# A change to a kernel

A Trainium2 kernel in Tile for eight cores. Each change is traced through the code before it is run; then its result is given, and at the end why.

## The inputs

From the reference program:

~~~python
kernel_name = 'mk_macaron_d2_jaxref_r8_199578'
~~~

The reference program's inputs, by name, type and shape, before any split over the cores:

~~~text
L0_attn_x: bfloat16 [8, 512, 128]
L0_attn_Wq: bfloat16 [128, 128]
L0_attn_Wk: bfloat16 [128, 128]
L0_attn_Wv: bfloat16 [128, 128]
L0_attn_Wo: bfloat16 [128, 128]
L0_attn_gamma: bfloat16 [128]
L0_attn_beta: bfloat16 [128]
L0_ffn_U1: bfloat16 [128, 32]
L0_ffn_V1: bfloat16 [32, 512]
L0_ffn_b1: bfloat16 [512]
L0_ffn_U2: bfloat16 [512, 32]
L0_ffn_V2: bfloat16 [32, 128]
L0_ffn_b2: bfloat16 [128]
L1_attn_Wq: bfloat16 [256, 128]
L1_attn_Wk: bfloat16 [256, 128]
L1_attn_Wv: bfloat16 [1024, 128]
L1_attn_Wo: bfloat16 [128, 1024]
L1_ffn_router_w: bfloat16 [8, 128]
L1_ffn_router_bias: bfloat16 [8]
L1_ffn_sw1: bfloat16 [128, 256]
L1_ffn_sw3: bfloat16 [128, 256]
L1_ffn_sw2: bfloat16 [256, 128]
L1_ffn_ew1: bfloat16 [8, 128, 128]
L1_ffn_ew2: bfloat16 [8, 128, 128]
~~~

## The kernel

This version passes the check below. Parts that the changes do not touch are left out, as marked.

~~~python
import numpy as np
import ml_dtypes
import concourse.bass as bass
from concourse import mybir
BF = mybir.dt.bfloat16
F32 = mybir.dt.float32
AF = mybir.ActivationFunctionType
OP = mybir.AluOpType
AX = mybir.AxisListType
P = 128
def input_shard_spec():
    return {"L0_attn_x": (("core_a", "core_b", "hbm"), None, None)}
TAIL = {"V": 125.0, "A": 155.0, "T": 190.0, "G": 130.0, "D": 1900.0}
def dve(n, psum=False, mode=1, ptr=0):
    return ((62 if psum else 66) + n / mode) / 0.96 + 60 * ptr
def act(n, psum=True, ptr=0):
    return n / 1.2 + (51 if psum else 93) + 93 * ptr
def pe(*ns):
    return sum(max(27.0, n / 1.95) for n in ns)
class PS:
    def __init__(self, tag, shape, dt):
        self.tag, self.shape, self.dt, self.t = tag, shape, dt, None
    def __getitem__(self, k):
        return self.t[k]
def base(k):
    if isinstance(k, PS):
        return k
    if isinstance(k, tuple):
        for z in k:
            b = base(z)
            if b is not None:
                return b
    return None
class Op:
    __slots__ = ("eng", "dur", "fn", "r", "w", "preds", "succs", "n", "prio", "end", "ndep", "tab", "bias")
class Sched:
    def __init__(self, slots, alloc):
        self.ops = []
        self.keep = []
        self.lastw, self.readers = {}, {}
        self.slots = slots
        self.alloc = alloc
        self.free = {e: 0.0 for e in TAIL}
        self.done = {}
        self.tab = None
        self.slot_free = {t: [0.0] * n for t, n in slots.items()}
        self.ps_left = {}
    def key(self, k):
        if isinstance(k, (PS, str, int)):
            return k
        if isinstance(k, tuple):
            return tuple(self.key(z) for z in k)
        self.keep.append(k)
        return ("id", id(k))
    def op(self, eng, dur, fn, r=(), w=(), tab=None, bias=0.0):
        o = Op()
        o.eng, o.dur, o.fn, o.tab, o.bias = eng, dur, fn, tab, bias
        o.r, o.w = [self.key(k) for k in r], [self.key(k) for k in w]
        o.preds, o.succs, o.n, o.end = set(), [], len(self.ops), None
        for k in o.r:
            if k in self.lastw:
                o.preds.add(self.lastw[k])
        for k in o.w:
            if k in self.lastw:
                o.preds.add(self.lastw[k])
            for q in self.readers.get(k, ()):
                o.preds.add(q)
        o.preds.discard(o)
        for k in o.r:
            self.readers.setdefault(k, []).append(o)
        for k in o.w:
            self.lastw[k] = o
            self.readers[k] = []
        for k in {base(z) for z in o.r + o.w} - {None}:
            self.ps_left[k] = self.ps_left.get(k, 0) + 1
        self.ops.append(o)
        return o
    @staticmethod
    def _tail(p, e):
        if p.eng == e == "T":
            return 0.0
        return TAIL["V" if p.eng == "VA" else p.eng]
    def run(self):
        ops = [o for o in self.ops if o.end is None]
        for o in ops:
            o.succs = []
        for o in ops:
            for p in o.preds:
                if p.end is None:
                    p.succs.append(o)
        for o in reversed(ops):
            o.prio = o.dur if not isinstance(o.dur, dict) else min(o.dur.values())
            o.prio += max((s.prio + self._tail(o, s.eng) for s in o.succs), default=0.0)
        for o in ops:
            o.ndep = sum(1 for p in o.preds if p.end is None)
        ready = [o for o in ops if o.ndep == 0]
        left = len(ops)
        while left:
            best = None
            cands = []
            for o in ready:
                engs = o.dur if isinstance(o.dur, dict) else {o.eng: o.dur}
                for e, d in engs.items():
                    t = 0.0
                    for p in o.preds:
                        t = max(t, p.end + self._tail(p, e))
                    k = next((b for b in map(base, o.w) if b is not None and b.t is None), None)
                    if k is not None:
                        fr = self.slot_free[k.tag]
                        if not fr:
                            continue
                        t = max(t, min(fr))
                    d2 = d
                    if e == "A" and o.tab is not None and self.tab is not None and self.tab not in o.tab:
                        t = max(t, self.free[e] + 1283)
                    s = max(t, self.free[e])
                    cands.append((s, o, e, d2))
            if not cands:
                raise RuntimeError("scheduler is stuck")
            smin = min(c[0] for c in cands)
            win = [c for c in cands if c[0] <= smin + 40]
            s, o, e, d = max(win, key=lambda c: (c[1].prio + c[1].bias - (200 if c[2] != "V" and isinstance(c[1].dur, dict) else 0), -c[1].n))
            for k in map(base, o.w):
                if k is not None and k.t is None:
                    fr = self.slot_free[k.tag]
                    fr.remove(min(fr))
                    k.t = self.alloc(k)
            if o.tab is not None and e == "A":
                if self.tab is None or self.tab not in o.tab:
                    self.tab = o.tab[0]
            o.fn(e) if isinstance(o.dur, dict) else o.fn()
            o.eng = e
            o.end = s + d
            self.free[e] = o.end
            for k in {base(z) for z in o.r + o.w} - {None}:
                self.ps_left[k] -= 1
                if self.ps_left[k] == 0:
                    self.slot_free[k.tag].append(o.end + TAIL[e])
            ready.remove(o)
            left -= 1
            for q in o.succs:
                q.ndep -= 1
                if q.ndep == 0:
                    ready.append(q)
def kernel(tc, ins, outs):
    from contextlib import ExitStack
    with ExitStack() as st:
        _body(tc, ins, outs, st)
def _body(tc, ins, outs, st):
    nc = tc.nc
    out = outs[0]
    cst = st.enter_context(tc.sbuf_pool(name="cst", bufs=1))
    slots = {"big": 2, "s": 4, "pt": 8, "qx": 5, "hh": 3, "hg": 3, "y": 3, "yT": 3, "fh": 4, "fsq": 2, "fu": 2, "ft": 2}
    pools = {t: st.enter_context((tc.psum_pool if t in ("big", "s") else tc.sbuf_pool)(name="p" + t, bufs=n)) for t, n in slots.items()}
    cnt = [0]
    def alloc(k):
        cnt[0] += 1
        return pools[k.tag].tile(k.shape, k.dt, name=f"{k.tag}{cnt[0]}", tag=k.tag)
    S = Sched(slots, alloc)
    op = S.op
    def sb(shape, dt=BF, name="t"):
        cnt[0] += 1
        return cst.tile(shape, dt, name=f"{name}_{cnt[0]}")
    mm = nc.tensor.matmul
    V, A, G = nc.vector, nc.scalar, nc.gpsimd
    def dma(dst, src, ns=100.0):
        op("D", ns, lambda: nc.sync.dma_start(out=dst[:] if not isinstance(dst, bass.AP) else dst, in_=src), w=[dst])
    def const_bf(arr, name, ns):
        t = nc.inline_tensor(np.ascontiguousarray(arr.astype(ml_dtypes.bfloat16)), name=name)
        s = sb(list(arr.shape), BF, name)
        dma(s, t[:], ns)
        return s
    def load(name, shape, ap, ns=100.0):
        t = sb(shape, BF, "w_" + name)
        dma(t, ap, ns)
        return t
    def memset(t, ap, val, ns=150.0, key=None):
        op("G", ns, lambda: G.memset(ap, val), w=[key if key is not None else t])
    x0 = []
    for i in range(4):
        x0.append(load(f"x{i}", [P, P], ins["L0_attn_x"][0, i * P:(i + 1) * P, :], 180))
    ident_np = np.eye(P, dtype=np.float32)
    triu_np = np.triu(np.ones((P, P), np.float32))
    hm0 = np.zeros((P, 16, P), np.float32)
    hm1 = np.zeros((P, 8, P), np.float32)
    for p in range(P):
        hm0[p, p // 8, :] = 1.0
        hm1[p, p // 16, :] = 1.0
    ident_t = const_bf(ident_np, "cid", 180)
    ident = ident_t[:]
    U1 = load("U1", [P, 32], ins["L0_ffn_U1"][:, :])
# ... lines 192 to 208 left out
    memset(gb, gb[:], 0.0, 240)
    op("D", 60, lambda: nc.sync.dma_start(out=gb[0:1, 0, :], in_=ins["L0_attn_gamma"].rearrange("(o d) -> o d", o=1)), w=[gb])
    op("D", 60, lambda: nc.sync.dma_start(out=gb[0:1, 1, :], in_=ins["L0_attn_beta"].rearrange("(o d) -> o d", o=1)), w=[gb])
    hm0s = const_bf(hm0, "hm0", 1450)
    rw = load("rw", [8, P], ins["L1_ffn_router_w"][:, :])
    rb = load("rb", [P, 8], ins["L1_ffn_router_bias"].rearrange("(o d) -> o d", o=1).broadcast_to([P, 8]))
    sw1 = load("sw1", [P, 256], ins["L1_ffn_sw1"][:, :], 180)
# ... lines 216 to 220 left out
    W1k = load("W1k", [P, 2, P], ins["L1_attn_Wk"].rearrange("(c p) d -> p c d", p=P), 360)
    W1v = load("W1v", [P, 8, P], ins["L1_attn_Wv"].rearrange("(c p) d -> p c d", p=P), 1450)
    W1o = load("W1o", [P, 8, P], ins["L1_attn_Wo"].rearrange("d (c p) -> d c p", p=P), 800)
    hm1s = const_bf(hm1, "hm1", 720)
    triu16_t = const_bf(16.0 * triu_np, "ctr", 180)
    triu16 = triu16_t[:]
    def tr(dst_ps, src):
        nc.tensor.transpose(dst_ps, src, ident[: src.shape[0], : src.shape[0]])
    def copy(dst, dkey, src, skey, n, psum=True, mode=1, bias=0.0):
        def f(e):
            d = dst() if callable(dst) else dst
            if e == "V":
                V.tensor_copy(d, src())
            else:
                A.copy(d, src())
        op("VA", {"V": dve(n, psum, mode), "A": act(n, psum)}, f, r=[skey], w=[dkey], bias=bias)
    ln_n = [0]
    def layernorm(x, xkey, dst, dkey):
        k = ln_n[0]
        ln_n[0] += 1
        mv, rs = sb([P, 2], F32, "mv"), sb([P, 1], F32, "rs")
        op("V", dve(P), lambda: V.bn_stats(bst[:, k, 0:6], x), r=[xkey, "bst"], w=[("bst", k)])
        op("V", 80, lambda: V.bn_aggr(mv[:], bst[:, k, :]), r=[("bst", k)], w=[mv])
        op("G", 505, lambda: G.tensor_tensor(rs[:], mv[:, 1:2], nhalf[:], op=OP.pow), r=[mv, nhalf], w=[rs])
        op("V", dve(P, ptr=1) - 10, lambda: V.tensor_scalar(dst, x, mv[:, 0:1], rs[:], op0=OP.subtract, op1=OP.mult),
           r=[xkey, mv, rs], w=[dkey])
    def ln_T(x, xkey):
        xn = sb([P, P], BF, "xn")
        layernorm(x, xkey, xn[:], xn)
        ps = PS("s", [P, P], BF)
        op("T", pe(P), lambda: tr(ps[:], xn[:]), r=[xn, ident_t], w=[ps])
        xT = sb([P, P], BF, "xT")
        copy(xT[:], xT, lambda: ps[:], ps, P, True, 2)
        return xT
# ... lines 255 to 263 left out
    def f_u2():
        for c in range(4):
            tr(pu2[:, c, :], U2[:, c, :])
# ... lines 267 to 275 left out
    op("V", dve(512, True), lambda: V.tensor_scalar(FW2[:], pw2[:], 0.5, None, op0=OP.mult), r=[pw2], w=[FW2])
    FW2h = sb([P, 4, P])
    op("G", 900, lambda: G.tensor_scalar(FW2h[:], FW2[:], 0.5, None, op0=OP.mult), r=[FW2], w=[FW2h])
    b2h = sb([P, P])
    op("G", 492, lambda: G.tensor_scalar(b2h[:], b2r[:], 0.5, None, op0=OP.mult), r=[b2r], w=[b2h])
    GT, GE, EX = "gelu_tanh", "gelu", "exp"
    fence = {}
    def ffn0_tile(x, xkey, native, tab_fence_out):
        xT = ln_T(x, xkey)
        ps = PS("s", [P, 4, P], F32)
        def f1():
            for c in range(4):
                mm(ps[:, c, :], FW1[:, c * P:(c + 1) * P], xT[:], start=True, stop=False)
                mm(ps[:, c, :], b1r[:, c * P:(c + 1) * P], onesb[:], start=False, stop=True)
        op("T", pe(*[P] * 8), f1, r=[xT, FW1, b1r, onesb], w=[ps])
        h = PS("fh", [P, 4, P], BF)
        if native:
            op("A", act(512), lambda: A.activation(h[:], ps[:], AF.Gelu_apprx_tanh), r=[ps], w=[h] + tab_fence_out, tab=(GT,))
        else:
            sq, u, t = PS("fsq", [P, 512], BF), PS("fu", [P, 512], F32), PS("ft", [P, 512], BF)
            flat = lambda: ps[:].rearrange("p a b -> p (a b)")
            op("A", act(512), lambda: A.activation(sq[:], flat(), AF.Square), r=[ps], w=[sq])
            op("V", dve(512), lambda: V.scalar_tensor_tensor(u[:], sq[:], 1.0 / 0.044715, flat(), op0=OP.add, op1=OP.mult), r=[sq, ps], w=[u])
            op("A", act(512, False), lambda: A.activation(t[:], u[:], AF.Tanh, scale=0.044715 * float(np.sqrt(2.0 / np.pi))),
               r=[u], w=[t], tab=(EX, GE, GT))
            op("V", dve(512), lambda: V.scalar_tensor_tensor(h[:].rearrange("p a b -> p (a b)"), t[:], 1.0, flat(), op0=OP.add, op1=OP.mult),
               r=[t, ps], w=[h])
        fw2 = FW2 if native else FW2h
        po = PS("s", [P, P], F32)
        def f2():
            for c in range(4):
                mm(po[:], h[:, c, :], fw2[:, c, :], start=(c == 0), stop=False)
            mm(po[:], onesb[:], b2h[:], start=False, stop=True)
        op("T", pe(*[P] * 5), f2, r=[h, fw2, b2h, onesb], w=[po])
        xo = sb([P, P], F32, "x")
        op("V", dve(P), lambda: V.tensor_tensor(xo[:], po[:], x, op=OP.add), r=[po, xkey], w=[xo])
        return xo
    x1 = [ffn0_tile(x0[i][:], x0[i], True, [("g0", i)]) for i in range(4)]
    w4 = sb([P, 4, P])
    pw = PS("s", [P, 4, P], BF)
    def f_w4():
        for c, w in enumerate(qkvo):
            tr(pw[:, c, :], w[:])
# ... lines 319 to 328 left out
    op("G", 400, lambda: G.tensor_copy(betb[:], gT[:, 1:2].broadcast_to([P, P])), r=[gT], w=[betb])
    WoG = sb([P, P])
    op("G", 574, lambda: G.tensor_scalar(WoG[:], w4[:, 3, :], gT[:, 0:1], None, op0=OP.mult), r=[w4, gT], w=[WoG])
# ... lines 332 to 334 left out
    copy(bWo[:], bWo, lambda: psb[:], psb, P)
    va = [sb([P, 16, 9], BF, "va0") for _ in range(4)]
    kT = [sb([P, P], BF, "kT") for _ in range(4)]
    qx = [PS("qx", [P, 16, P], BF) for _ in range(4)]
    xb = [sb([P, P], F32, "xb") for _ in range(4)]
    for i in range(4):
        memset(va[i], va[i][:, :, 8:9], 1.0, 60, key=(va[i], 1))
    mx = sb([P, 32], BF, "mx")
    def qkv0(i):
        xT = ln_T(x1[i][:], x1[i])
        pq = PS("s", [P, 3, P], F32)
        def f():
            mm(pq[:, 0, :], w4[:, 0, :], xT[:], start=True, stop=True)
            mm(pq[:, 1, :], w4[:, 1, :], xT[:], start=True, stop=True)
            mm(pq[:, 2, :], xT[:], w4[:, 2, :], start=True, stop=True)
        op("T", pe(P, P, P), f, r=[xT, w4], w=[pq])
        sq = sb([P, 2, P], BF, "sq")
        op("A", act(256), lambda: A.activation(sq[:], pq[:, 0:2, :], AF.Square), r=[pq], w=[sq])
        pn = PS("s", [P, 32], F32)
        def fn():
            for c in range(2):
                mm(pn[:, 16 * c:16 * c + 16], sq[:, c, :], hm0s[:, :, 0], start=True, stop=True)
        op("T", pe(16, 16), fn, r=[sq, hm0s], w=[pn])
        if i == 0:
            op("V", dve(32), lambda: V.tensor_copy(mx[:], pn[:]), r=[pn], w=["mx"])
        else:
            op("V", dve(32), lambda: V.tensor_tensor(mx[:], mx[:], pn[:], op=OP.max), r=[pn, "mx"], w=["mx"])
        q = sb([P, P], BF, "q")
        copy(q[:], q, lambda: pq[:, 0, :], pq, P)
        copy(kT[i][:], kT[i], lambda: pq[:, 1, :], pq, P)
        op("V", dve(2048, mode=2), lambda: V.tensor_tensor(qx[i][:], q[:, None, :].broadcast_to([P, 16, P]), hm0s[:], op=OP.mult),
           r=[q, hm0s], w=[qx[i]])
        copy(va[i][:, :, 0:8], (va[i], 0), lambda: pq[:, 2, :].rearrange("p (d h) -> p h d", h=16), pq, P)
        op("G", 409, lambda: G.tensor_tensor(xb[i][:], x1[i][:], bWo[:], op=OP.add), r=[x1[i], bWo], w=[xb[i]])
# ... lines 369 to 371 left out
    SAFE = 0.0
    mx2, mprod = sb([16, 2], F32, "mx2"), sb([16, 1], BF, "mprod")
    bnd, safe = sb([1, 1], F32, "bnd"), sb([1, 1], mybir.dt.int32, "safe")
# ... lines 375 to 379 left out
    op("V", dve(256), lambda: V.tensor_reduce(mx2[:], pt1[:], axis=AX.X, op=OP.max), r=[pt1], w=[mx2])
    op("V", 75, lambda: V.tensor_tensor(mprod[:], mx2[:, 0:1], mx2[:, 1:2], op=OP.mult), r=[mx2], w=[mprod])
    op("T", 200, lambda: tr(pt2[:], mprod[:]), r=[mprod, ident_t], w=[pt2])
    op("V", 90, lambda: V.tensor_reduce(bnd[:], pt2[:], axis=AX.X, op=OP.max), r=[pt2], w=[bnd])
    op("V", 75, lambda: V.tensor_scalar(safe[:], bnd[:], (SAFE / sc) ** 2, None, op0=OP.is_le), r=[bnd], w=[safe])
    osb = [sb([P, 16, 8], F32, "o") for i in range(4)]
    x2 = [sb([P, P], F32, "x") for i in range(4)]
    def attn0(i):
        o = osb[i]
        av = PS("s", [P, 16, 9], F32)
        for g in range(4):
            pT = PS("pt", [P, 4, 512], BF)
            for j0 in range(0, i + 1, 2):
                m = min(2, i + 1 - j0)
                sps = PS("big", [P, 2, 512], F32)
                def f(sps=sps, m=m, j0=j0, g=g):
                    for jj in range(m):
                        mm(sps[:, jj, :], kT[j0 + jj][:], qx[i][:, 4 * g:4 * g + 4, :].rearrange("p r t -> p (r t)"),
                           start=True, stop=True)
                op("T", pe(*[512] * m), f, r=[kT[j0 + jj] for jj in range(m)] + [qx[i]], w=[sps])
                op("A", act(512 * m), lambda pT=pT, sps=sps, j0=j0, m=m: A.activation(pT[:, j0:j0 + m, :], sps[:, :m, :], AF.Exp, scale=sc),
                   r=[sps] + [("g0", k) for k in range(4)], w=[(pT, j0)] + ([("pd", pT)] if j0 + m == i + 1 else []) + [("ex", i, g, j0)],
                   tab=(EX,))
            dg = lambda pT=pT: pT[:, i, :].rearrange("p (r t) -> p r t", r=4)
            op("G", 579, lambda dg=dg: G.affine_select(dg(), dg(), pattern=[[0, 4], [1, P]], compare_op=OP.is_ge, fill=0.0,
                                                       base=0, channel_multiplier=-1), w=[("pd", pT)])
            def fa(pT=pT, g=g):
                for r in range(4):
                    h = 4 * g + r
                    for j in range(i + 1):
                        mm(av[:, h, :], pT[:, j, r * P:(r + 1) * P], va[j][:, h, :], start=(j == 0), stop=(j == i))
            op("T", 28 * 4 * (i + 1), fa,
               r=[(pT, j0) for j0 in range(0, i + 1, 2)] + [("pd", pT)] + [(va[j], z) for j in range(i + 1) for z in (0, 1)], w=[av])
        rec = sb([P, 16, 1], F32, "rec")
        op("V", 165, lambda: V.reciprocal(rec[:], av[:, :, 8:9]), r=[av], w=[rec])
        op("V", dve(P), lambda: V.tensor_tensor(o[:], av[:, :, 0:8], rec[:].broadcast_to([P, 16, 8]), op=OP.mult), r=[av, rec], w=[o])
    NEAR = 2
    xkeep, fb = [], {}
    def true_max_attention():
        f = lambda shape, dt, n: cst.tile(shape, dt, name="fb_" + n)
        scr, pb, pTs = f([P, 512], F32, "scr"), f([P, 512], BF, "pb"), f([P, 4, P], BF, "pT")
        m1, r1 = f([P, 1], F32, "m1"), f([P, 1], F32, "r1")
        of, xn = [f([P, 16, 8], F32, f"o{i}") for i in range(4)], f([P, P], BF, "xn")
        st6, mv, rs = f([P, 9], F32, "st"), f([P, 2], F32, "mv"), f([P, 1], F32, "rs")
        xT = f([P, P], BF, "xT")
        pst = lambda tag, shape, dt: alloc(PS(tag, shape, dt))
        G.memset(st6[:, 6:8], 0.0)
        G.memset(st6[:, 8:9], 128e-5)
        with tc.For_i(0, 16) as hd:
            for i in range(4):
                n = (i + 1) * P
                ps = pst("s", [P, 512], F32)
                for j in range(i + 1):
                    mm(ps[:, j * P:(j + 1) * P], qx[i][:, bass.ds(hd, 1), :].rearrange("p o t -> p (o t)"), kT[j][:], start=True, stop=True)
                V.tensor_copy(scr[:, :n], ps[:, :n])
                G.affine_select(scr[:, n - P:n], scr[:, n - P:n], pattern=[[-1, P]], compare_op=OP.is_ge, fill=-3.0e38,
                                base=0, channel_multiplier=1)
                V.tensor_reduce(m1[:], scr[:, :n], axis=AX.X, op=OP.max)
                V.tensor_scalar(scr[:, :n], scr[:, :n], m1[:], None, op0=OP.subtract)
                A.activation(pb[:, :n], scr[:, :n], AF.Exp, scale=sc)
                pt = pst("s", [P, 4, P], BF)
                for j in range(i + 1):
                    tr(pt[:, j, :], pb[:, j * P:(j + 1) * P])
                V.tensor_copy(pTs[:, :i + 1, :], pt[:, :i + 1, :])
                pa = pst("s", [P, 9], F32)
                for j in range(i + 1):
                    mm(pa[:], pTs[:, j, :], va[j][:, bass.ds(hd, 1), :].rearrange("p o d -> p (o d)"), start=(j == 0), stop=(j == i))
                V.reciprocal(r1[:], pa[:, 8:9])
                V.tensor_scalar(of[i][:, bass.ds(hd, 1), :].rearrange("p o d -> p (o d)"), pa[:, 0:8], r1[:], None, op0=OP.mult)
        for i in range(4):
            ov = of[i][:].rearrange("p h d -> p (h d)")
            V.bn_stats(st6[:, 0:6], ov)
            V.bn_aggr(mv[:], st6[:])
            G.tensor_tensor(rs[:], mv[:, 1:2], nhalf[:], op=OP.pow)
            V.tensor_scalar(xn[:], ov, mv[:, 0:1], rs[:], op0=OP.subtract, op1=OP.mult)
            pt = pst("s", [P, P], BF)
            tr(pt[:], xn[:])
            V.tensor_copy(xT[:], pt[:])
            yp = pst("s", [P, P], F32)
            mm(yp[:], xT[:], WoG[:], start=True, stop=True)
            V.tensor_tensor(xb[i][:], yp[:], xb[i][:], op=OP.add)
        G.memset(WoG[:], 0.0)
        for i in range(4):
            if i < NEAR:
                G.memset(osb[i][:], 0.0)
            else:
                G.memset(qx[i][:], 0.0)
    def post0(i):
        o = osb[i]
        oT = ln_T(o[:].rearrange("p h d -> p (h d)"), o)
        yp = PS("s", [P, P], F32)
        op("T", pe(P), lambda: mm(yp[:], oT[:], WoG[:], start=True, stop=True), r=[oT, WoG], w=[yp])
        xo = x2[i]
        op("V", dve(P), lambda: V.tensor_tensor(xo[:], yp[:], xb[i][:], op=OP.add), r=[yp, xb[i]], w=[xo])
    for i in range(NEAR):
        attn0(i)
    with tc.manual_schedule():
        S.run()
    flag = nc.values_load(safe[:], min_val=0, max_val=1, skip_runtime_bounds_check_because="is_le yields 0 or 1")
    with tc.If(flag == 0, preferred_fallthrough_block=False):
        true_max_attention()
    for i in range(NEAR, 4):
        attn0(i)
    for i in range(4):
        post0(i)
    exps = [("ex", i, g, j0) for i in range(4) for g in range(4) for j0 in range(0, i + 1, 2)]
    x3 = [ffn0_tile(x2[i][:], x2[i], False, []) for i in range(4)]
    def wT(src, n, name):
        dst = sb([P, n, P], BF, name)
        keys = []
        for a in range(0, n, 4):
            m = min(4, n - a)
            ps = PS("s", [P, 4, P], BF)
            def f(ps=ps, a=a, m=m):
                for c in range(m):
                    tr(ps[:, c, :], src[:, a + c, :])
            op("T", pe(*[P] * m), f, r=[src, ident_t], w=[ps])
            copy(dst[:, a:a + m, :], (dst, a), lambda ps=ps, m=m: ps[:, :m, :], ps, P * m, True, 2)
            keys.append((dst, a))
        return dst, keys
# ... lines 500 to 504 left out
    op("G", 200, lambda: G.tensor_scalar(rb2[:], rb[:], 2.0, None, op0=OP.mult), r=[rb], w=[rb2])
# ... lines 506 to 510 left out
        xT = ln_T(x, xkey)
# ... lines 512 to 514 left out
        def f():
            for k in range(2):
                mm(pa[:, k * P:(k + 1) * P], sw1[:, k * P:(k + 1) * P], xT[:], start=True, stop=True)
            for k in range(2):
                mm(pa[:, (2 + k) * P:(3 + k) * P], sw3[:, k * P:(k + 1) * P], xT[:], start=True, stop=True)
# ... lines 520 to 523 left out
        op("V", 70, lambda: V.tensor_scalar(s2[:], th8[:], 1.0, None, op0=OP.add), r=[th8], w=[s2])
        op("V", 75, lambda: V.scalar_tensor_tensor(sel2[:], th8[:], 1.0, rb2[:], op0=OP.add, op1=OP.add), r=[th8, rb2], w=[sel2])
        op("V", 77, lambda: V.max(m8[:], sel2[:]), r=[sel2], w=[m8])
        sm, den = sb([P, 8], F32), sb([P, 1], F32)
        op("V", 200, lambda: V.scalar_tensor_tensor(sm[:], sel2[:], m8[:, 1:2], s2[:], op0=OP.is_ge, op1=OP.mult, accum_out=den[:]),
           r=[sel2, m8, s2], w=[sm, den])
        d2, hf, rr, gm = sb([P, 1], F32), sb([P, 1], F32), sb([P, 1], F32), sb([P, 8], F32)
        op("V", 70, lambda: V.tensor_scalar(d2[:], den[:], 2e-9, None, op0=OP.add), r=[den], w=[d2])
        op("V", 70, lambda: V.tensor_scalar(hf[:], den[:], 2e-9, 0.5, op0=OP.is_le, op1=OP.mult), r=[den], w=[hf])
        op("V", 75, lambda: V.reciprocal(rr[:], d2[:]), r=[d2], w=[rr])
        op("V", 195, lambda: V.tensor_scalar(gm[:], sel2[:], m8[:, 1:2], hf[:], op0=OP.is_ge, op1=OP.mult), r=[sel2, m8, hf], w=[gm])
        g = sb([P, 8], BF, "g")
        op("V", 140, lambda: V.scalar_tensor_tensor(g[:], sm[:], rr[:], gm[:], op0=OP.mult, op1=OP.max), r=[sm, rr, gm], w=[g])
# ... lines 537 to 539 left out
        op("V", dve(256), lambda: V.scalar_tensor_tensor(si[:], th[:], 1.0, pa[:, 0:2 * P], op0=OP.add, op1=OP.mult), r=[th, pa], w=[si])
        op("V", dve(256), lambda: V.scalar_tensor_tensor(sh[:].rearrange("p a b -> p (a b)"), si[:], 0.5, pa[:, 2 * P:4 * P], op0=OP.mult, op1=OP.mult),
           r=[si, pa], w=[sh])
# ... lines 543 to 548 left out
        hh, hg = PS("hh", [P, 8, P], BF), PS("hg", [P, 8, P], BF)
# ... lines 550 to 554 left out
        op("V", dve(1024), lambda: V.tensor_tensor(hg[:], pg[:], hh[:], op=OP.mult), r=[pg, hh], w=[hg])
# ... lines 556 to 562 left out
        op("V", dve(P), lambda: V.scalar_tensor_tensor(xo, po[:], 0.5, x, op0=OP.mult, op1=OP.add), r=[po, xkey], w=[xokey])
    x4 = []
    for i in range(4):
        xo = sb([P, P], F32, "x")
        moe_tile(x3[i][:], x3[i], xo[:], xo, exps)
        x4.append(xo)
    qx1 = [PS("qx", [P, 16, P], BF) for _ in range(4)]
    kT1 = [sb([P, 2, P], BF, "kT1") for _ in range(4)]
    va1 = [sb([P, 16, 65], BF, "va1") for _ in range(4)]
    for i in range(4):
        memset(va1[i], va1[i][:, :, 64:65], 1.0, 60, key=(va1[i], 2))
    def qkv1(i):
        xT = ln_T(x4[i][:], x4[i])
        pq = PS("s", [P, 4, P], F32)
        def f():
            for c in range(2):
                mm(pq[:, c, :], W1qT[:, c, :], xT[:], start=True, stop=True)
                mm(pq[:, 2 + c, :], W1kT[:, c, :], xT[:], start=True, stop=True)
        op("T", pe(*[P] * 4), f, r=[xT] + kq + kk, w=[pq])
        q = sb([P, 2, P], BF, "q1")
        copy(q[:], q, lambda: pq[:, 0:2, :], pq, 256)
        copy(kT1[i][:], kT1[i], lambda: pq[:, 2:4, :], pq, 256)
        for c in range(2):
            op("V", dve(1024, mode=2),
               lambda c=c: V.tensor_tensor(qx1[i][:, 8 * c:8 * c + 8, :], q[:, c, None, :].broadcast_to([P, 8, P]), hm1s[:], op=OP.mult),
               r=[q, hm1s], w=[(qx1[i], c)])
        for c in range(2):
            vps = PS("s", [P, 512], F32)
            op("T", pe(512), lambda c=c, vps=vps: mm(vps[:], xT[:], W1vT[:, 4 * c:4 * c + 4, :].rearrange("p a b -> p (a b)"),
                                                     start=True, stop=True), r=[xT] + kv, w=[vps])
            copy(va1[i][:, 8 * c:8 * c + 8, 0:64], (va1[i], c), lambda vps=vps: vps[:].rearrange("p (h e) -> p h e", e=64), vps, 512)
    for i in range(4):
        qkv1(i)
    x5 = []
    def attn1(i):
        y = PS("y", [P, 16, 64], BF)
        for g in range(4):
            c = g // 2
            pT = PS("pt", [P, 4, 512], BF)
            for j0 in range(0, i + 1, 2):
                m = min(2, i + 1 - j0)
                sps = PS("big", [P, 2, 512], F32)
                def f(sps=sps, m=m, j0=j0, g=g, c=c):
                    for jj in range(m):
                        mm(sps[:, jj, :], kT1[j0 + jj][:, c, :],
                           qx1[i][:, 4 * g:4 * g + 4, :].rearrange("p r t -> p (r t)"), start=True, stop=True)
                op("T", pe(*[512] * m), f, r=[kT1[j0 + jj] for jj in range(m)] + [(qx1[i], c)], w=[sps])
                op("A", act(512 * m), lambda pT=pT, sps=sps, j0=j0, m=m: A.activation(pT[:, j0:j0 + m, :], sps[:, :m, :], AF.Square, bias=4.0),
                   r=[sps], w=[(pT, j0)] + ([("pd", pT)] if j0 + m == i + 1 else []))
            dg = lambda pT=pT: pT[:, i, :].rearrange("p (r t) -> p r t", r=4)
# ... lines 613 to 629 left out
            op("V", 69, lambda av=av, rec=rec: V.tensor_scalar(rec[:], av[:, :, 64:65], 32e-12, None, op0=OP.add), r=[av], w=[rec])
            op("V", 94, lambda rec=rec, rec2=rec2: V.reciprocal(rec2[:], rec[:]), r=[rec], w=[rec2])
            op("V", dve(256), lambda av=av, rec2=rec2, g=g: V.tensor_tensor(
                y[:, 4 * g:4 * g + 4, :], av[:, :, 0:64], rec2[:].broadcast_to([P, 4, 64]), op=OP.mult), r=[av, rec2], w=[(y, g)])
        yf = lambda: y[:].rearrange("p h e -> p (h e)")
        yT = PS("yT", [P, 8, P], BF)
# ... lines 636 to 648 left out
        op("V", dve(P), lambda: V.tensor_tensor(xo[:], yp[:], x4[i][:], op=OP.add), r=[yp, x4[i]], w=[xo])
# ... lines 650 to 653 left out
    every = [sb([P, 8, P], BF, "every") for i in range(4)]
    with tc.collective(replica_groups=[list(range(8))], shared_outs=[e[:] for e in every], sems=4) as cc:
        for i in range(4):
            moe_tile(x5[i][:], x5[i], mine[i][:], mine[i], [])
            op("G", 100, lambda i=i: cc.remote_dma_broadcast_einops(every[i][:], mine[i][:], remote_sem=cc.sems[i], repeat="R p f -> S p R f"),
               r=[mine[i]], w=[("sent", i)])
        with tc.manual_schedule():
            S.run()
        for i in range(4):
            cc.wait_inc(cc.sems[i], 16, acquire=[every[i][:]])
            nc.sync.dma_start(out=out[:, i * P:(i + 1) * P, :].rearrange("r p d -> p r d"), in_=every[i][:])
~~~

## The check

Each version is built for the chip and then run in the instruction-level simulator with its race detector on. The run must end, and the outputs must be finite and agree with the reference within bounds. A version can fail by a data race, a semaphore race, a deadlock, NaN or inf, wrong values, a read of memory that it has not written, or a refusal by the build. The simulator fills memory that was never written with NaN and refuses most reads of bytes that still belong to an earlier tile. Tile gives a tile its slot at its first write; tiles of one tag take their slots in the order in which the code first writes them, while other ready work may be reordered; a deadlock over slots is found when the kernel is built.

## Change 1, to the kernel above

~~~diff
--- before.py
+++ after.py
@@ -32,7 +32,9 @@
                 return b
     return None
 class Op:
-    __slots__ = ("eng", "dur", "fn", "r", "w", "preds", "succs", "n", "prio", "end", "ndep", "tab", "bias")
+    __slots__ = ("engs", "fn", "r", "w", "preds", "succs", "n", "prio", "end", "ndep", "tab", "phase", "ctx", "out",
+                 "names", "bases", "wb", "first", "eng", "start")
+BIAS = {}
 class Sched:
     def __init__(self, slots, alloc):
         self.ops = []
@@ -40,11 +42,8 @@
         self.lastw, self.readers = {}, {}
         self.slots = slots
         self.alloc = alloc
-        self.free = {e: 0.0 for e in TAIL}
-        self.done = {}
-        self.tab = None
-        self.slot_free = {t: [0.0] * n for t, n in slots.items()}
-        self.ps_left = {}
+        self.phase = 0
+        self.ctx = None
     def key(self, k):
         if isinstance(k, (PS, str, int)):
             return k
@@ -52,11 +51,13 @@
             return tuple(self.key(z) for z in k)
         self.keep.append(k)
         return ("id", id(k))
-    def op(self, eng, dur, fn, r=(), w=(), tab=None, bias=0.0):
+    def op(self, eng, dur, fn, r=(), w=(), tab=None):
         o = Op()
-        o.eng, o.dur, o.fn, o.tab, o.bias = eng, dur, fn, tab, bias
+        o.engs = list(dur.items()) if isinstance(dur, dict) else [(eng, dur)]
+        o.fn, o.tab, o.phase, o.ctx = fn, tab, self.phase, self.ctx
+        o.out = isinstance(dur, dict)
         o.r, o.w = [self.key(k) for k in r], [self.key(k) for k in w]
-        o.preds, o.succs, o.n, o.end = set(), [], len(self.ops), None
+        o.preds, o.succs, o.n = set(), [], len(self.ops)
         for k in o.r:
             if k in self.lastw:
                 o.preds.add(self.lastw[k])
@@ -71,77 +72,104 @@
         for k in o.w:
             self.lastw[k] = o
             self.readers[k] = []
-        for k in {base(z) for z in o.r + o.w} - {None}:
-            self.ps_left[k] = self.ps_left.get(k, 0) + 1
+        o.bases = {base(z) for z in o.r + o.w} - {None}
         self.ops.append(o)
         return o
-    @staticmethod
-    def _tail(p, e):
-        if p.eng == e == "T":
-            return 0.0
-        return TAIL["V" if p.eng == "VA" else p.eng]
-    def run(self):
-        ops = [o for o in self.ops if o.end is None]
-        for o in ops:
+    def prepare(self):
+        for o in self.ops:
+            o.wb = {base(z) for z in o.w} - {None}
+        for o in self.ops:
             o.succs = []
-        for o in ops:
+        for o in self.ops:
             for p in o.preds:
-                if p.end is None:
-                    p.succs.append(o)
-        for o in reversed(ops):
-            o.prio = o.dur if not isinstance(o.dur, dict) else min(o.dur.values())
-            o.prio += max((s.prio + self._tail(o, s.eng) for s in o.succs), default=0.0)
-        for o in ops:
-            o.ndep = sum(1 for p in o.preds if p.end is None)
-        ready = [o for o in ops if o.ndep == 0]
-        left = len(ops)
-        while left:
-            best = None
-            cands = []
-            for o in ready:
-                engs = o.dur if isinstance(o.dur, dict) else {o.eng: o.dur}
-                for e, d in engs.items():
-                    t = 0.0
-                    for p in o.preds:
-                        t = max(t, p.end + self._tail(p, e))
-                    k = next((b for b in map(base, o.w) if b is not None and b.t is None), None)
-                    if k is not None:
-                        fr = self.slot_free[k.tag]
+                p.succs.append(o)
+        for o in reversed(self.ops):
+            o.prio = min(d for e, d in o.engs)
+            o.prio += max((s.prio + (0.0 if o.engs[0][0] == s.engs[0][0] == "T" else TAIL[o.engs[0][0]]) for s in o.succs), default=0.0)
+    def plan(self, bias=None):
+        bias = BIAS if bias is None else bias
+        free = {e: 0.0 for e in TAIL}
+        tab = None
+        slot_free = {t: [0.0] * n for t, n in self.slots.items()}
+        left = {}
+        for o in self.ops:
+            o.end = None
+            o.ndep = len(o.preds)
+            for b in o.bases:
+                left[b] = left.get(b, 0) + 1
+        pr = {o: o.prio + bias.get(o.ctx, 0.0) for o in self.ops}
+        order, placed = [], set()
+        for phase in range(1 + max(o.phase for o in self.ops)):
+            ready = [[o, None] for o in self.ops if o.phase == phase and o.ndep == 0]
+            todo = sum(1 for o in self.ops if o.phase == phase)
+            if phase:
+                for e in "VATG":
+                    free[e] += 450.0
+            while todo:
+                cands = []
+                smin = 1e18
+                for it in ready:
+                    o = it[0]
+                    if it[1] is None:
+                        it[1] = {}
+                        for e, d in o.engs:
+                            t = 0.0
+                            for p in o.preds:
+                                x = p.end + (0.0 if p.eng == e == "T" else TAIL[p.eng])
+                                if x > t:
+                                    t = x
+                            it[1][e] = t
+                    sl = 0.0
+                    if o.wb and not o.wb <= placed:
+                        k = next(k for k in o.wb if k not in placed)
+                        fr = slot_free[k.tag]
                         if not fr:
                             continue
-                        t = max(t, min(fr))
-                    d2 = d
-                    if e == "A" and o.tab is not None and self.tab is not None and self.tab not in o.tab:
-                        t = max(t, self.free[e] + 1283)
-                    s = max(t, self.free[e])
-                    cands.append((s, o, e, d2))
-            if not cands:
-                raise RuntimeError("scheduler is stuck")
-            smin = min(c[0] for c in cands)
-            win = [c for c in cands if c[0] <= smin + 40]
-            s, o, e, d = max(win, key=lambda c: (c[1].prio + c[1].bias - (200 if c[2] != "V" and isinstance(c[1].dur, dict) else 0), -c[1].n))
-            for k in map(base, o.w):
-                if k is not None and k.t is None:
-                    fr = self.slot_free[k.tag]
+                        sl = min(fr)
+                    for e, d in o.engs:
+                        t = max(it[1][e], sl, free[e])
+                        if e == "A" and o.tab is not None and tab not in o.tab:
+                            t = max(t, free[e] + 1283)
+                        if t < smin:
+                            smin = t
+                        cands.append((t, o, e, d, it))
+                if not cands:
+                    raise RuntimeError("scheduler is stuck")
+                best = None
+                for c in cands:
+                    if c[0] <= smin + 40:
+                        v = pr[c[1]] - (200 if c[1].out and c[2] != c[1].engs[0][0] else 0)
+                        if best is None or v > best[0]:
+                            best = (v, c)
+                s, o, e, d, it = best[1]
+                o.first = [k for k in o.wb if k not in placed]
+                placed.update(o.first)
+                for k in o.first:
+                    fr = slot_free[k.tag]
                     fr.remove(min(fr))
-                    k.t = self.alloc(k)
-            if o.tab is not None and e == "A":
-                if self.tab is None or self.tab not in o.tab:
-                    self.tab = o.tab[0]
-            o.fn(e) if isinstance(o.dur, dict) else o.fn()
-            o.eng = e
-            o.end = s + d
-            self.free[e] = o.end
-            for k in {base(z) for z in o.r + o.w} - {None}:
-                self.ps_left[k] -= 1
-                if self.ps_left[k] == 0:
-                    self.slot_free[k.tag].append(o.end + TAIL[e])
-            ready.remove(o)
-            left -= 1
-            for q in o.succs:
-                q.ndep -= 1
-                if q.ndep == 0:
-                    ready.append(q)
+                if o.tab is not None and e == "A" and tab not in o.tab:
+                    tab = o.tab[0]
+                o.eng, o.start, o.end = e, s, s + d
+                free[e] = o.end
+                for k in o.bases:
+                    left[k] -= 1
+                    if left[k] == 0:
+                        slot_free[k.tag].append(o.end + TAIL[e])
+                order.append(o)
+                ready.remove(it)
+                todo -= 1
+                for q in o.succs:
+                    q.ndep -= 1
+                    if q.ndep == 0 and q.phase == phase:
+                        ready.append([q, None])
+        return order, max(o.end for o in self.ops)
+    def emit(self, order, phase):
+        for o in order:
+            if o.phase != phase:
+                continue
+            for k in o.first:
+                k.t = self.alloc(k)
+            o.names = o.fn(o.eng) if o.out else o.fn()
 def kernel(tc, ins, outs):
     from contextlib import ExitStack
     with ExitStack() as st:
@@ -150,7 +178,7 @@
     nc = tc.nc
     out = outs[0]
     cst = st.enter_context(tc.sbuf_pool(name="cst", bufs=1))
-    slots = {"big": 2, "s": 4, "pt": 8, "qx": 5, "hh": 3, "hg": 3, "y": 3, "yT": 3, "fh": 4, "fsq": 2, "fu": 2, "ft": 2}
+    slots = {"big": 2, "s": 4, "pt": 8, "hh": 3, "hg": 3, "y": 3, "yT": 3, "fh": 4, "fsq": 2, "fu": 2, "ft": 2}
     pools = {t: st.enter_context((tc.psum_pool if t in ("big", "s") else tc.sbuf_pool)(name="p" + t, bufs=n)) for t, n in slots.items()}
     cnt = [0]
     def alloc(k):
@@ -181,11 +209,13 @@
         x0.append(load(f"x{i}", [P, P], ins["L0_attn_x"][0, i * P:(i + 1) * P, :], 180))
     ident_np = np.eye(P, dtype=np.float32)
     triu_np = np.triu(np.ones((P, P), np.float32))
-    hm0 = np.zeros((P, 16, P), np.float32)
-    hm1 = np.zeros((P, 8, P), np.float32)
+    hm0 = np.zeros((P, 4, P), np.float32)
+    hm1 = np.zeros((P, 2, P), np.float32)
+    hs = np.zeros((P, 16), np.float32)
     for p in range(P):
-        hm0[p, p // 8, :] = 1.0
-        hm1[p, p // 16, :] = 1.0
+        hm0[p, p // 8 % 4, :] = 1.0
+        hm1[p, p // 16 % 2, :] = 1.0
+        hs[p, p // 8] = 1.0
     ident_t = const_bf(ident_np, "cid", 180)
     ident = ident_t[:]
     U1 = load("U1", [P, 32], ins["L0_ffn_U1"][:, :])
@@ -209,7 +239,8 @@
     memset(gb, gb[:], 0.0, 240)
     op("D", 60, lambda: nc.sync.dma_start(out=gb[0:1, 0, :], in_=ins["L0_attn_gamma"].rearrange("(o d) -> o d", o=1)), w=[gb])
     op("D", 60, lambda: nc.sync.dma_start(out=gb[0:1, 1, :], in_=ins["L0_attn_beta"].rearrange("(o d) -> o d", o=1)), w=[gb])
-    hm0s = const_bf(hm0, "hm0", 1450)
+    hm0s = const_bf(hm0, "hm0", 360)
+    hss = const_bf(hs, "hs", 100)
     rw = load("rw", [8, P], ins["L1_ffn_router_w"][:, :])
     rb = load("rb", [P, 8], ins["L1_ffn_router_bias"].rearrange("(o d) -> o d", o=1).broadcast_to([P, 8]))
     sw1 = load("sw1", [P, 256], ins["L1_ffn_sw1"][:, :], 180)
@@ -221,19 +252,16 @@
     W1k = load("W1k", [P, 2, P], ins["L1_attn_Wk"].rearrange("(c p) d -> p c d", p=P), 360)
     W1v = load("W1v", [P, 8, P], ins["L1_attn_Wv"].rearrange("(c p) d -> p c d", p=P), 1450)
     W1o = load("W1o", [P, 8, P], ins["L1_attn_Wo"].rearrange("d (c p) -> d c p", p=P), 800)
-    hm1s = const_bf(hm1, "hm1", 720)
+    hm1s = const_bf(hm1, "hm1", 180)
     triu16_t = const_bf(16.0 * triu_np, "ctr", 180)
     triu16 = triu16_t[:]
     def tr(dst_ps, src):
         nc.tensor.transpose(dst_ps, src, ident[: src.shape[0], : src.shape[0]])
-    def copy(dst, dkey, src, skey, n, psum=True, mode=1, bias=0.0):
+    def copy(dst, dkey, src, skey, n, psum=True, mode=1):
         def f(e):
             d = dst() if callable(dst) else dst
-            if e == "V":
-                V.tensor_copy(d, src())
-            else:
-                A.copy(d, src())
-        op("VA", {"V": dve(n, psum, mode), "A": act(n, psum)}, f, r=[skey], w=[dkey], bias=bias)
+            return V.tensor_copy(d, src()) if e == "V" else A.copy(d, src())
+        op("VA", {"V": dve(n, psum, mode), "A": act(n, psum)}, f, r=[skey], w=[dkey])
     ln_n = [0]
     def layernorm(x, xkey, dst, dkey):
         k = ln_n[0]
@@ -242,7 +270,8 @@
         op("V", dve(P), lambda: V.bn_stats(bst[:, k, 0:6], x), r=[xkey, "bst"], w=[("bst", k)])
         op("V", 80, lambda: V.bn_aggr(mv[:], bst[:, k, :]), r=[("bst", k)], w=[mv])
         op("G", 505, lambda: G.tensor_tensor(rs[:], mv[:, 1:2], nhalf[:], op=OP.pow), r=[mv, nhalf], w=[rs])
-        op("V", dve(P, ptr=1) - 10, lambda: V.tensor_scalar(dst, x, mv[:, 0:1], rs[:], op0=OP.subtract, op1=OP.mult),
+        op("VG", {"V": dve(P, ptr=1) - 10, "G": 574},
+           lambda e: (V if e == "V" else G).tensor_scalar(dst, x, mv[:, 0:1], rs[:], op0=OP.subtract, op1=OP.mult),
            r=[xkey, mv, rs], w=[dkey])
     def ln_T(x, xkey):
         xn = sb([P, P], BF, "xn")
@@ -310,7 +339,11 @@
         xo = sb([P, P], F32, "x")
         op("V", dve(P), lambda: V.tensor_tensor(xo[:], po[:], x, op=OP.add), r=[po, xkey], w=[xo])
         return xo
-    x1 = [ffn0_tile(x0[i][:], x0[i], True, [("g0", i)]) for i in range(4)]
+    x1 = []
+    for i in range(4):
+        S.ctx = ("ffn0", i)
+        x1.append(ffn0_tile(x0[i][:], x0[i], True, [("g0", i)]))
+    S.ctx = "w0"
     w4 = sb([P, 4, P])
     pw = PS("s", [P, 4, P], BF)
     def f_w4():
@@ -335,12 +368,14 @@
     copy(bWo[:], bWo, lambda: psb[:], psb, P)
     va = [sb([P, 16, 9], BF, "va0") for _ in range(4)]
     kT = [sb([P, P], BF, "kT") for _ in range(4)]
-    qx = [PS("qx", [P, 16, P], BF) for _ in range(4)]
+    qx = [sb([P, 4, P], BF, "qx") for _ in range(4)]
     xb = [sb([P, P], F32, "xb") for _ in range(4)]
     for i in range(4):
         memset(va[i], va[i][:, :, 8:9], 1.0, 60, key=(va[i], 1))
     mx = sb([P, 32], BF, "mx")
+    q0 = []
     def qkv0(i):
+        S.ctx = ("qkv0", i)
         xT = ln_T(x1[i][:], x1[i])
         pq = PS("s", [P, 3, P], F32)
         def f():
@@ -353,16 +388,17 @@
         pn = PS("s", [P, 32], F32)
         def fn():
             for c in range(2):
-                mm(pn[:, 16 * c:16 * c + 16], sq[:, c, :], hm0s[:, :, 0], start=True, stop=True)
-        op("T", pe(16, 16), fn, r=[sq, hm0s], w=[pn])
+                mm(pn[:, 16 * c:16 * c + 16], sq[:, c, :], hss[:], start=True, stop=True)
+        op("T", pe(16, 16), fn, r=[sq, hss], w=[pn])
         if i == 0:
             op("V", dve(32), lambda: V.tensor_copy(mx[:], pn[:]), r=[pn], w=["mx"])
         else:
             op("V", dve(32), lambda: V.tensor_tensor(mx[:], mx[:], pn[:], op=OP.max), r=[pn, "mx"], w=["mx"])
         q = sb([P, P], BF, "q")
+        q0.append(q)
         copy(q[:], q, lambda: pq[:, 0, :], pq, P)
         copy(kT[i][:], kT[i], lambda: pq[:, 1, :], pq, P)
-        op("V", dve(2048, mode=2), lambda: V.tensor_tensor(qx[i][:], q[:, None, :].broadcast_to([P, 16, P]), hm0s[:], op=OP.mult),
+        op("V", dve(512, mode=2), lambda: V.tensor_tensor(qx[i][:], q[:, None, :].broadcast_to([P, 4, P]), hm0s[:], op=OP.mult),
            r=[q, hm0s], w=[qx[i]])
         copy(va[i][:, :, 0:8], (va[i], 0), lambda: pq[:, 2, :].rearrange("p (d h) -> p h d", h=16), pq, P)
         op("G", 409, lambda: G.tensor_tensor(xb[i][:], x1[i][:], bWo[:], op=OP.add), r=[x1[i], bWo], w=[xb[i]])
@@ -385,6 +421,7 @@
     osb = [sb([P, 16, 8], F32, "o") for i in range(4)]
     x2 = [sb([P, P], F32, "x") for i in range(4)]
     def attn0(i):
+        S.ctx = ("attn0", i)
         o = osb[i]
         av = PS("s", [P, 16, 9], F32)
         for g in range(4):
@@ -394,7 +431,8 @@
                 sps = PS("big", [P, 2, 512], F32)
                 def f(sps=sps, m=m, j0=j0, g=g):
                     for jj in range(m):
-                        mm(sps[:, jj, :], kT[j0 + jj][:], qx[i][:, 4 * g:4 * g + 4, :].rearrange("p r t -> p (r t)"),
+                        rows = slice(32 * g, 32 * g + 32)
+                        mm(sps[:, jj, :], kT[j0 + jj][rows, :], qx[i][rows, :, :].rearrange("p r t -> p (r t)"),
                            start=True, stop=True)
                 op("T", pe(*[512] * m), f, r=[kT[j0 + jj] for jj in range(m)] + [qx[i]], w=[sps])
                 op("A", act(512 * m), lambda pT=pT, sps=sps, j0=j0, m=m: A.activation(pT[:, j0:j0 + m, :], sps[:, :m, :], AF.Exp, scale=sc),
@@ -421,7 +459,7 @@
         m1, r1 = f([P, 1], F32, "m1"), f([P, 1], F32, "r1")
         of, xn = [f([P, 16, 8], F32, f"o{i}") for i in range(4)], f([P, P], BF, "xn")
         st6, mv, rs = f([P, 9], F32, "st"), f([P, 2], F32, "mv"), f([P, 1], F32, "rs")
-        xT = f([P, P], BF, "xT")
+        xT, qh = f([P, P], BF, "xT"), f([P, P], BF, "qh")
         pst = lambda tag, shape, dt: alloc(PS(tag, shape, dt))
         G.memset(st6[:, 6:8], 0.0)
         G.memset(st6[:, 8:9], 128e-5)
@@ -429,8 +467,9 @@
             for i in range(4):
                 n = (i + 1) * P
                 ps = pst("s", [P, 512], F32)
+                G.tensor_tensor(qh[:], q0[i][:], hss[:, bass.ds(hd, 1)].broadcast_to([P, P]), op=OP.mult)
                 for j in range(i + 1):
-                    mm(ps[:, j * P:(j + 1) * P], qx[i][:, bass.ds(hd, 1), :].rearrange("p o t -> p (o t)"), kT[j][:], start=True, stop=True)
+                    mm(ps[:, j * P:(j + 1) * P], qh[:], kT[j][:], start=True, stop=True)
                 V.tensor_copy(scr[:, :n], ps[:, :n])
                 G.affine_select(scr[:, n - P:n], scr[:, n - P:n], pattern=[[-1, P]], compare_op=OP.is_ge, fill=-3.0e38,
                                 base=0, channel_multiplier=1)
@@ -465,6 +504,7 @@
             else:
                 G.memset(qx[i][:], 0.0)
     def post0(i):
+        S.ctx = ("post0", i)
         o = osb[i]
         oT = ln_T(o[:].rearrange("p h d -> p (h d)"), o)
         yp = PS("s", [P, P], F32)
@@ -473,17 +513,22 @@
         op("V", dve(P), lambda: V.tensor_tensor(xo[:], yp[:], xb[i][:], op=OP.add), r=[yp, xb[i]], w=[xo])
     for i in range(NEAR):
         attn0(i)
-    with tc.manual_schedule():
-        S.run()
-    flag = nc.values_load(safe[:], min_val=0, max_val=1, skip_runtime_bounds_check_because="is_le yields 0 or 1")
-    with tc.If(flag == 0, preferred_fallthrough_block=False):
-        true_max_attention()
+    S.phase = 1
+    S.ctx = None
+    def branch():
+        flag = nc.values_load(safe[:], min_val=0, max_val=1, skip_runtime_bounds_check_because="is_le yields 0 or 1")
+        with tc.If(flag == 0, preferred_fallthrough_block=False):
+            true_max_attention()
     for i in range(NEAR, 4):
         attn0(i)
     for i in range(4):
         post0(i)
     exps = [("ex", i, g, j0) for i in range(4) for g in range(4) for j0 in range(0, i + 1, 2)]
-    x3 = [ffn0_tile(x2[i][:], x2[i], False, []) for i in range(4)]
+    x3 = []
+    for i in range(4):
+        S.ctx = ("ffn1", i)
+        x3.append(ffn0_tile(x2[i][:], x2[i], False, []))
+    S.ctx = "w1"
     def wT(src, n, name):
         dst = sb([P, n, P], BF, name)
         keys = []
@@ -563,15 +608,17 @@
         op("V", dve(P), lambda: V.scalar_tensor_tensor(xo, po[:], 0.5, x, op0=OP.mult, op1=OP.add), r=[po, xkey], w=[xokey])
     x4 = []
     for i in range(4):
+        S.ctx = ("moe0", i)
         xo = sb([P, P], F32, "x")
         moe_tile(x3[i][:], x3[i], xo[:], xo, exps)
         x4.append(xo)
-    qx1 = [PS("qx", [P, 16, P], BF) for _ in range(4)]
+    qx1 = [sb([P, 2, 2, P], BF, "qx1") for _ in range(4)]
     kT1 = [sb([P, 2, P], BF, "kT1") for _ in range(4)]
     va1 = [sb([P, 16, 65], BF, "va1") for _ in range(4)]
     for i in range(4):
         memset(va1[i], va1[i][:, :, 64:65], 1.0, 60, key=(va1[i], 2))
     def qkv1(i):
+        S.ctx = ("qkv1", i)
         xT = ln_T(x4[i][:], x4[i])
         pq = PS("s", [P, 4, P], F32)
         def f():
@@ -582,10 +629,9 @@
         q = sb([P, 2, P], BF, "q1")
         copy(q[:], q, lambda: pq[:, 0:2, :], pq, 256)
         copy(kT1[i][:], kT1[i], lambda: pq[:, 2:4, :], pq, 256)
-        for c in range(2):
-            op("V", dve(1024, mode=2),
-               lambda c=c: V.tensor_tensor(qx1[i][:, 8 * c:8 * c + 8, :], q[:, c, None, :].broadcast_to([P, 8, P]), hm1s[:], op=OP.mult),
-               r=[q, hm1s], w=[(qx1[i], c)])
+        op("V", dve(512, mode=2) + 30,
+           lambda: V.tensor_tensor(qx1[i][:], q[:, :, None, :].broadcast_to([P, 2, 2, P]),
+                                   hm1s[:, None, :, :].broadcast_to([P, 2, 2, P]), op=OP.mult), r=[q, hm1s], w=[qx1[i]])
         for c in range(2):
             vps = PS("s", [P, 512], F32)
             op("T", pe(512), lambda c=c, vps=vps: mm(vps[:], xT[:], W1vT[:, 4 * c:4 * c + 4, :].rearrange("p a b -> p (a b)"),
@@ -595,6 +641,7 @@
         qkv1(i)
     x5 = []
     def attn1(i):
+        S.ctx = ("attn1", i)
         y = PS("y", [P, 16, 64], BF)
         for g in range(4):
             c = g // 2
@@ -604,9 +651,12 @@
                 sps = PS("big", [P, 2, 512], F32)
                 def f(sps=sps, m=m, j0=j0, g=g, c=c):
                     for jj in range(m):
-                        mm(sps[:, jj, :], kT1[j0 + jj][:, c, :],
-                           qx1[i][:, 4 * g:4 * g + 4, :].rearrange("p r t -> p (r t)"), start=True, stop=True)
-                op("T", pe(*[512] * m), f, r=[kT1[j0 + jj] for jj in range(m)] + [(qx1[i], c)], w=[sps])
+                        for z in range(2):
+                            a = 2 * (g % 2) + z
+                            rows = slice(32 * a, 32 * a + 32)
+                            mm(sps[:, jj, 256 * z:256 * z + 256], kT1[j0 + jj][rows, c, :],
+                               qx1[i][rows, c, :, :].rearrange("p r t -> p (r t)"), start=True, stop=True)
+                op("T", pe(*[512] * m), f, r=[kT1[j0 + jj] for jj in range(m)] + [qx1[i]], w=[sps])
                 op("A", act(512 * m), lambda pT=pT, sps=sps, j0=j0, m=m: A.activation(pT[:, j0:j0 + m, :], sps[:, :m, :], AF.Square, bias=4.0),
                    r=[sps], w=[(pT, j0)] + ([("pd", pT)] if j0 + m == i + 1 else []))
             dg = lambda pT=pT: pT[:, i, :].rearrange("p (r t) -> p r t", r=4)
@@ -654,11 +704,17 @@
     every = [sb([P, 8, P], BF, "every") for i in range(4)]
     with tc.collective(replica_groups=[list(range(8))], shared_outs=[e[:] for e in every], sems=4) as cc:
         for i in range(4):
+            S.ctx = ("moe1", i)
             moe_tile(x5[i][:], x5[i], mine[i][:], mine[i], [])
             op("G", 100, lambda i=i: cc.remote_dma_broadcast_einops(every[i][:], mine[i][:], remote_sem=cc.sems[i], repeat="R p f -> S p R f"),
                r=[mine[i]], w=[("sent", i)])
+        S.prepare()
+        order, _ = S.plan()
         with tc.manual_schedule():
-            S.run()
+            S.emit(order, 0)
+        branch()
+        with tc.manual_schedule():
+            S.emit(order, 1)
         for i in range(4):
             cc.wait_inc(cc.sems[i], 16, acquire=[every[i][:]])
             nc.sync.dma_start(out=out[:, i * P:(i + 1) * P, :].rearrange("r p d -> p r d"), in_=every[i][:])
~~~

### Trace

1. The hunks, in order.
 - `Op` slots change: `dur` and `bias` go; `engs`, `phase`, `ctx`, `out`, `first`, `wb` and others come. `BIAS = {}` is added.
 - `Sched` loses its live clocks. `op` records phase and bases. `run` splits into `prepare`, `plan` and `emit`.
 - Tag `qx` (5 slots of `[P,16,P]`) is dropped from `slots`.
 - `hm0` shrinks to `[P,4,P]` and `hm1` to `[P,2,P]`; `hs`/`hss` `[P,16]` is new.
 - `copy` loses `bias`. The last layernorm op may go to V or G.
 - `S.ctx` labels are added.
 - `qx` becomes four persistent `[P,4,P]` tiles; the list `q0` is added; `pn` uses `hss`.
 - attn0 scores contract 32 rows, `rows = slice(32 * g, 32 * g + 32)`.
 - The fallback gains `qh` and a G product.
 - `S.phase = 1` and `branch()` replace the first run; the branch is emitted inside `tc.collective`.
 - `qx1` becomes `[P,2,2,P]` with one write. attn1 scores become two 32-row matmuls per `jj`, each into half of `sps[:, jj, :]`.

2. Planner. Can a phase-0 op depend on phase 1? `preds` come only from `lastw` and `readers` of earlier ops, and the phase only rises, so no. In phase 0 an op that becomes ready must satisfy `q.phase == phase`. A later op whose predecessors all finished in phase 0 has `ndep == 0` and enters the ready list built at the start of phase 1. All ops are placed once.
 On the first trip `tab` is None: `None not in o.tab` is true, so 1283 is added and then `tab = o.tab[0]`. No error arises. `p.eng` is set before any successor is costed. `TAIL` is indexed by V, A, T, G or D only, since `engs` for a copy holds "V" and "A" rather than "VA". Closed.

3. Slots. Does `emit` create tiles in planned order? `o.first` is the set of unplaced bases that the op writes. `k.t = self.alloc(k)` runs just before `o.fn`, and emission follows `order` within a phase. A slot is given out in the plan only after `left[k] == 0`, meaning every op on the old tile is already earlier in `order`. The emitted order therefore has all accesses of the old tile ahead of the new first write.
 The fallback takes "s" tiles by `alloc(PS(...))` between phases. Phase-0 PS tiles have all their ops in phase 0 (attn0(0) and attn0(1) are complete there), so no tile of the shown code is held across the branch. Closed.

4. `qx` for heads. In attn0, head h = 4g+r has rows 8h to 8h+7. For g = 0 rows 0–31 hold heads 0–3; for g = 2 rows 64–95 hold heads 8–11; for g = 3 rows 96–127 hold heads 12–15. The mask `p // 8 % 4` is r inside that block. The 32-row product with `kT[j][rows, :]` drops only rows that were zero in the old mask. Columns are r·128+t, as `fa` reads with `pT[:, j, r * P:(r + 1) * P]`. Values agree.
 Start partitions 0, 32, 64 and 96 are legal row-tile starts.

5. attn0 banks. `sps` is `[P,2,512]` F32: 4096 bytes, two banks. `mm(sps[:, jj, :], ...)` gives jj = 0 to one bank and jj = 1 to the other, both from row tile 32g. Can row tiles of different g meet in one bank? A later g that takes the same "big" slot must wait for the Exp that read the old tile, and that Exp waited for its matmuls. One row tile per bank at a time; this holds for i = 0 (m = 1), i = 1 (m = 2) and i = 3 (two tiles). Closed.

6. Layernorm on G. `(V if e == "V" else G).tensor_scalar(dst, x, mv[:, 0:1], rs[:], ...)`: the x operands shown are x0, x1, osb and x4, which are SBUF; `mv`, `rs` and `xn` are SBUF. No PSUM operand reaches G in the printed calls. Closed.

7. Fallback. `SAFE = 0.0` makes `safe` 1 only when `bnd <= 0`, so with ordinary data the branch runs. It reads `q0[i][:]`, appended in `qkv0` and written by `copy(q[:], q, ...)` in phase 0, and `hss`, written by a DMA in phase 0. `qh` is written by G before `mm(ps..., qh[:], kT[j][:])` reads it. `hs[p, p // 8]` selects head hd over rows 8hd to 8hd+7: head 0, head 7 (rows 56–63) and head 15 (rows 120–127) match the old mask. Tile orders the reuse of `qh` over i.
 After it `qx[2]` and `qx[3]` are zeroed, so attn0(2) and attn0(3) see scores of 0 and Exp of 1; `WoG` is zero and `xb` carries the result. Finite. Closed.

8. The branch inside `tc.collective`. Only `remote_dma_broadcast_einops` and the later waits use `cc.sems`, and those stand in phase 1. Nothing printed in the branch touches `every` or a `cc` semaphore. Whether the builder accepts an If there is not shown; nothing printed forbids it, and the verdict does not rest on it.

9. `qx1` product. `q[:, :, None, :]` has free steps 128, 0, 1 and `hm1s[:, None, :, :]` has 0, 128, 1: three free dimensions each, within the three-dimensional patterns of the Vector tensor_tensor. Both inputs start at partition 0. The reader now keys `qx1[i]`, the same key as the writer. SBUF use falls (20 KiB of `qx` slots become 8 KiB of `qx` and `qx1` together, and the masks shrink), so space is no concern.

10. attn1 values. For g = 1, c = 0: a = 2 and 3, rows 64–95 and 96–127, heads 4–5 and 6–7. Output columns 0–255 and 256–511 correspond to r = 0,1 and 2,3. For g = 2, c = 1: a = 0 and 1, heads 8–11. The mapping is right.

11. attn1 banks. Do the two z matmuls share a bank? `sps[:, jj, 256 * z:256 * z + 256]`: one jj is 512 F32 = 2048 bytes, exactly one bank. z = 0 writes bytes 0–1023 and z = 1 writes bytes 1024–2047 of that bank, each on all 128 output partitions, hence all four quadrants.
 For i = 0, g = 0, jj = 0: z = 0 uses rows 0–31 and z = 1 uses rows 32–63. For i = 3, g = 3, j0 = 2, jj = 1: rows 64–95 and then 96–127. These are two row tiles issued back to back from one `f`, with no op, reader or wait between them.

12. Does queue order make that safe? The Trainium skill's page on TensorE says matmuls of different row groups run concurrently in the array, starting about 4 ns apart, while finishing in program order. Its PSUM page says different row tiles may not access one bank at the same time, that software must synchronise them, and that such writes into one bank × quadrant raise PSUM_COLLISION at four or more fp32 columns. Here there are 256 columns. Disjoint columns do not help, because collision goes by bank and quadrant. Tile leaves two TensorE instructions in queue order only, and this pair is exactly the case where that is not enough.
 `start=True` on z = 1 clears only written-bits, and nothing accumulates there, so values alone would be right. The fault is the unordered pair of bank accesses.

13. Schedule dependence: planner order cannot separate them, since both lie in one `fn`. It occurs for every i, g and jj of attn1. Lines 613 to 629 of attn1 are left out, but they come after `f` and cannot come between its two matmuls.

14. Forecast. The planner, slots, head masks and fallback close. The certain fault is the pair of row tiles writing one PSUM bank in attn1, met on every schedule at the first attn1 score tile. It should be reported as a bank conflict under data race. The remaining doubt is whether the detector models concurrency of row tiles on one engine.

Verdict before the run: it fails with a data race (chance of passing: 27 in 100).

### Result

The version failed with a data race.

~~~text
concourse.bass_interp.WorkerRaceCondition: Worker process crashed during simulation: 1 (exit code 1), 2 (exit code 1), 3 (exit code 1), 4 (exit code 1), 5 (exit code 1), 6 (exit code 1), 7 (exit code 1), 8 (exit code 1)
Worker 1 raised bass_rust.PsumBankConflict: PSUM bank conflict (core 0): PE WRITE(big578_1772) and the earlier PE WRITE(big578_1772) both use PSUM bank 0, partitions 0-31, and nothing orders them: the earlier instruction is PE instruction #2046 and engine PE is only synchronized with PE instructions through #2038. PSUM collision: two Tensor Engine matmuls from different row tiles (stationary operands at SBUF partitions 0 and 32, tiling mode 32x128) write the same PSUM bank quadrant (partitions 0-127 and 0-127) without ordering. The PE array runs different row tiles of one tiling mode concurren [cut]
Prior Instruction I-1773 :  PE Matmult wait:S[DVE_88]>=233 out=[dt.float32@big578_1772_set:[[1024, 128], [1, 256]]] in=[dt.bfloat16@qx1_243_372_set:[[512, 32], [1, 256]], dt.bfloat16@kT1_246_375_set:[[256, 32], [1, 128]]] start_tensor_calc=True stop_tensor_calc=True tile_size=(32, 128) tile_position=(0, 0) ldweights=False  layer=timed_kernel
Current Instruction I-1774 :  PE Matmult out=[dt.float32@big578_1772_set+256:[[1024, 128], [1, 256]]] in=[dt.bfloat16@qx1_243_372_set+16384:[[512, 32], [1, 256]], dt.bfloat16@kT1_246_375_set+8192:[[256, 32], [1, 128]]] start_tensor_calc=True stop_tensor_calc=True tile_size=(32, 128) tile_position=(32, 0) ldweights=False  layer=timed_kernel
Prior Instruction Traceback:
File "kernel.py", line 176, in kernel
_body(tc, ins, outs, st)
File "kernel.py", line 717, in _body
S.emit(order, 1)
File "kernel.py", line 172, in emit
o.names = o.fn(o.eng) if o.out else o.fn()
~~~

## Trying a fix

Steps 11 and 12 found it. I-1773 and I-1774 are the z = 0 and z = 1 matmuls: tile positions (0, 0) and (32, 0), outputs at big578_1772_set and +256, both in bank 0. PE #2046 is the earlier write; PE is synchronized only through #2038.

~~~diff
--- before.py
+++ after.py
@@ -655,8 +655,10 @@
                             a = 2 * (g % 2) + z
                             rows = slice(32 * a, 32 * a + 32)
-                            mm(sps[:, jj, 256 * z:256 * z + 256], kT1[j0 + jj][rows, c, :],
+                            mm(sps[:, z, 256 * jj:256 * jj + 256], kT1[j0 + jj][rows, c, :],
                                qx1[i][rows, c, :, :].rearrange("p r t -> p (r t)"), start=True, stop=True)
                 op("T", pe(*[512] * m), f, r=[kT1[j0 + jj] for jj in range(m)] + [qx1[i]], w=[sps])
-                op("A", act(512 * m), lambda pT=pT, sps=sps, j0=j0, m=m: A.activation(pT[:, j0:j0 + m, :], sps[:, :m, :], AF.Square, bias=4.0),
+                op("A", act(512 * m), lambda pT=pT, sps=sps, j0=j0, m=m: A.activation(
+                    pT[:, j0:j0 + m, :].rearrange("p j (z c) -> p j z c", c=256),
+                    sps[:, :, :256 * m].rearrange("p z (j c) -> p j z c", c=256), AF.Square, bias=4.0),
                    r=[sps], w=[(pT, j0)] + ([("pd", pT)] if j0 + m == i + 1 else []))
             dg = lambda pT=pT: pT[:, i, :].rearrange("p (r t) -> p r t", r=4)
~~~

Each bank of `sps` now belongs to one z, hence one row tile; its two jj writes stay in queue order. The next tile in the slot waits for Square, which waited for both banks. Square restores the column order of `pT`, and for m = 1 it reads only the written halves. No space is added. The risks are its three-dimensional free pattern and a later fault in attn1 or the second MoE layer that the conflict hid. Chance of passing: 85 in 100.

The patched version passed the check.

The pass confirms that giving each bank one row tile removes the conflict and that Square accepts the three-dimensional free patterns; the patched version was not run on a chip. The patch cures the fault and adds no wait. It keeps the 32-row products and small masks whole. Its price is that a tile with m = 1 now occupies half of each of two banks. The printed code shows no other place to mend.

## Why change 1 failed

The rule comes from the Trainium skill's PSUM page: different row tiles may not write one PSUM bank at once, and software has to keep them apart. Before the change each `jj` of `attn1` was one full-height matmul that filled its bank, so a bank had a single writer before Square read it.

A chip would be harmed too: the PSUM page measured two row tiles writing one bank and quadrant raising error 1004 at four or more columns.

The trace in hindsight. The forecast before the first run was right, and steps 11 and 12 decided it.

Step 6's list of x operands is incomplete: x2, x3 and x5 also reach `ln_T`. The printed code makes x2 and x3 with `sb`, in SBUF; the lines that make x5 are left out.

Step 8 left open whether an If inside `tc.collective` is accepted; the failing version reached simulation with instructions of `S.emit(order, 1)`, which stands after `branch()`, so the build accepted it, and the patched version, which keeps that If, passed. Step 14's doubt about the detector is settled by the message.

When matmuls of one tiling mode take row slices that fall in different row tiles, as when a full-height matmul is split, check whether two of them write the same PSUM bank and quadrant with no wait or explicit drain that orders them; disjoint columns and queue order do not separate them.
